# A change to a kernel

A Trainium2 kernel in raw Bass. Each change is traced through the code before it is run; then its result is given, and at the end why.

## The inputs

From the reference program:

~~~python
kernel_name = 'mk_adaln_d1_jaxref_r4_555c22'
~~~

The reference program's inputs, by name, type and shape:

~~~text
L0_attn_x: float32 [4, 512, 512]
L0_attn_Wq: float32 [512, 2048]
L0_attn_bq: float32 [2048]
L0_attn_Wk: float32 [512, 2048]
L0_attn_bk: float32 [2048]
L0_attn_Wv: float32 [512, 2048]
L0_attn_bv: float32 [2048]
L0_attn_Wo: float32 [2048, 512]
L0_attn_bo: float32 [512]
L0_ffn_gate_weight: float32 [8, 512]
L0_ffn_w_gate: float32 [8, 352, 512]
L0_ffn_w_up: float32 [8, 352, 512]
L0_ffn_w_down: float32 [8, 512, 352]
L0_ffn_sw_gate: float32 [704, 512]
L0_ffn_sw_up: float32 [704, 512]
L0_ffn_sw_down: float32 [512, 704]
L0_c: float32 [4, 512]
L0_wmod: float32 [512, 3072]
~~~

## The kernel

This version passes the check below. Parts that the changes do not touch are left out, as marked.

~~~python
from contextlib import ExitStack
import numpy as np
import concourse.bass as bass
from concourse import mybir
F32 = mybir.dt.float32
F32R = mybir.dt.float32r
I32 = mybir.dt.int32
U32 = mybir.dt.uint32
ALU = mybir.AluOpType
ACT = mybir.ActivationFunctionType
AX_X = mybir.AxisListType.X
P = 128
D = 512
DC = D // P
B = 4
T = 512
TT = T // P
NT = B * TT
N = B * T
H = 16
HP = H // 2
HD = H * P
NIT = HP * B
TRI = TT * (TT + 1) // 2 * P
E = 8
F = 352
FC = 3
FK = [P, P, F - 2 * P]
NX = E + 2
WG, WU, WD = 0, DC * F, 2 * DC * F
WE = 2 * DC * F + FC * D
NCH = 4 * NIT
CH = NX * WE // NCH
NSLOT = 2 * NT + E - 1
NB1 = 6
NB2 = NT - NB1
R0 = NT + NB1
Z0 = R0 + NSLOT
NJ = Z0 + NB2
NOH = 40
WGA = F + E
WUA = DC * WGA
WDA = WUA + DC * F
W0 = WE + DC * E
W1 = 2 * W0
MOD_PIECES = {1: 2, 3: 3, 5: 4, 9: 5}
MOD_STORES = {3: 2, 5: 3, 7: 4, 11: 5}
SCALE = float(1.0 / np.sqrt(np.float32(P)))
MASKED = -(2.0 ** 100)
EPS = 1e-5
assert CH * NCH == NX * WE and NSLOT % 2 == 1 and R0 % 2 == 0 and NB1 % 2 == 0 and F == sum(FK)
# ... lines 52 to 57 stand in the diff
PT_GROUPS = [[(0, 0)], [(1, 0), (3, (TT - 1) * P)], [(2, 0)]]
PT_AT = [0, T, 2 * T]
S_PARTS = [(0, 1), (2,), (3,)]
PT_LEN = [T, T, 2 * P]
COEFS = [("iota", NT * E), ("keep", E * NT), ("edges", E * NT), ("one_e", E), ("tiles", NSLOT * E),
         ("lane", P), ("slot_tile", NOH), ("token", NT)]
COEF_AT = {name: sum(w for _, w in COEFS[:i]) for i, (name, _) in enumerate(COEFS)}
COEF_W = sum(w for _, w in COEFS)
def coefficients():
    e, t, j = np.arange(E), np.arange(NT), np.arange(NSLOT)
    rows = {
        "iota": np.tile(e - E, NT),
        "keep": np.tile(t > 0, E),
        "edges": np.tile(P * t, E),
        "one_e": np.ones(E),
        "tiles": np.repeat(j, E),
        "lane": np.arange(P),
        "slot_tile": np.arange(NOH),
        "token": P * t,
    }
    flat = np.concatenate([np.asarray(rows[name], np.float32) for name, _ in COEFS])
    out = np.array(np.broadcast_to(flat, (P, COEF_W)))
    out[:, COEF_AT["token"]:COEF_AT["token"] + NT] += np.arange(P, dtype=np.float32)[:, None]
    return out
def adaln_layer(nc, x, wq, bq, wk, bk, wv, bv, wo, bo, gate_t, wexp, c_t, wmod, ident_in, causal_in,
                tri_in, coef_in, out):
    ctx = ExitStack()
    with ctx:
        def sem(name):
            return ctx.enter_context(nc.semaphore(name))
        def sbuf(scope, name, shape, dt=F32):
            return scope.enter_context(nc.sbuf_tensor(name, shape, dt))
# ... lines 90 to 93 left out
        wx_hi_d = dram("experts_hi", (P, NX * WE))
        wx_lo_d = dram("experts_lo", (P, NX * WE))
        rows_d = dram("ffn_rows", (N, D))
        y_d = dram("slot_results", (NSLOT * P, D))
        bank = [ctx.enter_context(nc.psum_tensor(f"bank{i}", [P, T], F32)) for i in range(8)]
# ... lines 99 to 138 left out
        wv_lo = sbuf(s2, "wv_lo", [P, DC, 2 * P], F32R)
        k_hi = sbuf(s2, "k_hi", [P, 2, T], F32R)
        k_lo = sbuf(s2, "k_lo", [P, 2, T], F32R)
        q_hi = sbuf(s2, "q_hi", [P, 2, T], F32R)
        q_lo = sbuf(s2, "q_lo", [P, 2, T], F32R)
        q_raw = sbuf(s2, "q_raw", [P, H, 64])
        wo_hi = sbuf(s2, "wo_hi", [P, 2, D], F32R)
        wo_lo = sbuf(s2, "wo_lo", [P, 2, D], F32R)
        v_hi = sbuf(s2, "v_hi", [P, TT, 2 * P], F32R)
        v_lo = sbuf(s2, "v_lo", [P, TT, 2 * P], F32R)
        o_hi = sbuf(s2, "o_hi", [P, 2, T], F32R)
        o_lo = sbuf(s2, "o_lo", [P, 2, T], F32R)
        prob = sbuf(s2, "prob", [P, 2, TRI])
        pt_hi = sbuf(s2, "pt_hi", [P, TRI], F32R)
        pt_lo = sbuf(s2, "pt_lo", [P, TRI], F32R)
        row_max = sbuf(s2, "row_max", [P, 2, TT])
        neg_max = sbuf(s2, "neg_max", [P, 2, TT])
        row_sum = sbuf(s2, "row_sum", [P, 2, TT])
        row_inv = sbuf(s2, "row_inv", [P, 2, TT])
        ch_raw = sbuf(s2, "ch_raw", [P, 2, CH])
        ch_hi = sbuf(s2, "ch_hi", [P, 2, CH], F32R)
        ch_lo = sbuf(s2, "ch_lo", [P, 2, CH], F32R)
        s2.close()
        s12.close()
        s3 = ExitStack()
        mods = sbuf(s3, "mods", [P, B, 4, D])
        s3a = ExitStack()
        lane_hot = sbuf(s3a, "lane_hot", [P, 2, NT, P], F32R)
        s3a.close()
        xr = sbuf(s3, "xr", [P, TT, D])
        h2 = sbuf(s3, "h2", [P, TT, D])
        xin = sbuf(s3, "xin", [P, 2, D])
# ... lines 171 to 179 stand in the diff
        sc = sbuf(s3, "sc", [P, NT, E])
# ... lines 181 to 188 stand in the diff
        ones = sbuf(s3, "ones", [P, P])
        oh1 = sbuf(s3, "oh1", [P, NT, E])
        oh2 = sbuf(s3, "oh2", [P, NT, E])
        hot = sbuf(s3, "hot", [P, NT, E])
        slot_base = sbuf(s3, "slot_base", [P, NT, E])
        cnt_et = sbuf(s3, "cnt_et", [P, E, NT])
        cum_et = sbuf(s3, "cum_et", [P, E, NT])
        over = sbuf(s3, "over", [P, E, NT])
        r1 = sbuf(s3, "r1", [P, 8, NT])
        e1 = sbuf(s3, "e1", [P, 4, E])
        pos_i = sbuf(s3, "pos_i", [P, 2, NT], U32)
        pos_b = sbuf(s3, "pos_bits", [P, 2, 2, NT], U32)
        pos_f = sbuf(s3, "pos_parts", [P, 2, 2, NT])
        tile_eq = sbuf(s3, "tile_eq", [P, 2, NT, NOH])
        tile_hot = sbuf(s3, "tile_hot", [P, 2, NT, NOH], F32R)
        ids = sbuf(s3, "slot_tokens", [P, NSLOT], U32)
        j_le = sbuf(s3, "j_le", [P, NSLOT, E])
# ... lines 206 to 211 stand in the diff
            a = coef[:, COEF_AT[name]:COEF_AT[name] + width]
            return a.rearrange(*dims[0:1], **dims[1]) if dims else a
        const_ld = sem("const_ld")
        c_ld = sem("c_ld")
        stage_ld = [sem(f"stage_ld{s}") for s in range(3)]
        x_ld = sem("x_ld")
        silu_c = sem("silu_c")
        mod_full = sem("mod_full")
        mod_ev = sem("mod_ev")
        mod_st = [sem("mod_st0"), sem("mod_st1")]
        modt_full = sem("modt_full")
        modc_ok = sem("modc_ok")
        wq_hi_ok = sem("wq_hi_ok")
        wq_ok = sem("wq_ok")
        dchain = sem("dve_chain")
        mh_ok = sem("minus_half_ok")
        split_hi = sem("split_hi")
        ln_chain = sem("ln_chain")
        ln_var = sem("ln_var")
        ln_seed = sem("ln_seed")
        xn_ok = sem("xn_ok")
        tx_full = sem("tx_full")
        hf_ok = sem("h_full_ok")
        hhi_ok = sem("h_hi_ok")
        hlo_ok = sem("h_lo_ok")
        q_full = sem("q_full")
        q_ev = sem("q_ev")
        q_st = [sem(f"q_st{s}") for s in range(4)]
        wk_ld = sem("wk_ld")
        wv_ld = sem("wv_ld")
        wo_ld = sem("wo_ld")
        wk_ok = sem("wk_ok")
        wv_ok = sem("wv_ok")
        wv_hi_ok = sem("wv_hi_ok")
        wo_ok = sem("wo_ok")
# ... lines 247 to 249 left out
        k_full = sem("k_full")
# ... lines 251 to 254 left out
        v_ok = sem("v_ok")
# ... lines 256 to 259 left out
        s_exp = sem("s_exp")
# ... lines 261 to 264 left out
        pt_ok = sem("pt_ok")
# ... lines 266 to 271 left out
        ch_ok = sem("ch_ok")
        ch_st = [sem("ch_st0"), sem("ch_st1")]
# ... lines 274 to 285 left out
        g_hi_ok = sem("g_hi_ok")
        h2_ok = sem("h2_ok")
        h2_st = sem("h2_st")
        g_ok = sem("g_ok")
# ... lines 290 to 334 left out
        def walk_steps(eng, step):
            step(0, 0, True, False)
            with eng.Fori(0, HP - 1) as p:
# ... lines 338 to 340 left out
            for b in range(1, B):
                step(HP - 1, b, False, b == B - 1)
# ... lines 343 to 353 left out
        load_at = {what: i for i, what in enumerate(loads)}
# ... lines 355 to 362 left out
        def _(sp):
            sp.dma_start(c_in[:, :, :], c_t.rearrange("(c p) b -> p c b", p=P)).then_inc(c_ld, 16)
            sp.dma_start(x_in, x_t[:, 0:TT, :]).then_inc(x_ld, 16)
            for i, (kind, m) in enumerate(loads[:-1]):
# ... lines 367 to 378 left out
                src = (wmod_v if kind == "mod" else wq_v)[:, :, m * D:(m + 1) * D]
                sp.dma_start(stage[i % 3], src).then_inc(stage_ld[i % 3], 16)
# ... lines 381 to 390 left out
                    sp.wait_ge(tx_full, b * TT + TT)
                    sp.dma_start(x_in, x_t[:, bass.ds((b + 1) * TT, TT), :]).then_inc(x_ld, 16)
                for j in range(H):
                    sp.wait_ge(q_ev, b * H + (j + 1))
                    sp.dma_start(q_v[:, bass.ds(b, 1), j, :], q_out[:, j % 4, :].unsqueeze(1))\
                      .then_inc(q_st[j % 4], 16)
                    if not more and j == 3:
                        sp.wait_ge(mod_full, 3)
                        i = len(loads) - 1
                        sp.dma_start(stage[i % 3], wmod_v[:, :, 5 * D:6 * D]).then_inc(stage_ld[i % 3], 16)
                    if not more and j in MOD_STORES:
                        store_mod(MOD_STORES[j])
            def store_mod(m):
                sp.wait_ge(mod_ev, m + 1)
                sp.dma_start(mod_d[:, m * D:(m + 1) * D], mod_row[:, m % 2, :]).then_inc(mod_st[m % 2], 16)
            with sp.Fori(0, B - 1) as b:
                q_rows(b, True)
            q_rows(B - 1, False)
            stage1_over(sp)
            def load_q(p, b):
                sp.dma_start(q_raw[:, :, :], q_v[:, b, :, bass.ds(p * 64, 64)]).then_inc(q_ld, 16)
            load_q(0, 0)
            for s in range(2):
                sp.dma_start(ch_raw[:, s, :], wexp[:, s * CH:(s + 1) * CH]).then_inc(ch_ld[s], 16)
            def load_mods(b):
                sp.wait_ge(v_full, (NIT - B + b) * 2 + 2)
                sp.dma_start(mods[:, b, :, :].rearrange("p k d -> p (k d)"),
                             mod_d[b:b + 1, 2 * D:6 * D].to_broadcast([P, 4 * D])).then_inc(mods_ld[b], 16)
            def load_xr(b):
                if b:
                    sp.wait_ge(x1_ok, b)
                sp.dma_start(xr[:, :, :], x_t[:, b * TT:(b + 1) * TT, :]).then_inc(xr_ld, 16)
# ... lines 423 to 431 stand in the diff
                    else:
                        to = slice(at + DC * E, end + DC * E)
                        sp.dma_start(w[:, to].bitcast(F32), wx_d[:, src]).then_inc(we_ld[k], 16)
# ... lines 435 to 442 stand in the diff
                if tail >= 0:
                    load_mods(tail)
                    load_xr(tail)
                if not last:
                    sp.wait_ge(q_ok, n * 2 + 2)
                    load_q(p if b < B - 1 else p + 1, (b + 1) % B)
                if b == 1 and not (isinstance(p, int) and p == HP - 1):
                    nxt = (p + 1) * 2 * P
                    sp.wait_ge(wk_ok, p + 1)
                    sp.dma_start(wk_raw[:, :, :], wk_v[:, :, bass.ds(nxt, 2 * P)]).then_inc(wk_ld, 16)
                    sp.wait_ge(wv_ok, p + 1)
                    sp.dma_start(wv_raw[:, :, :], wv_v[:, :, bass.ds(nxt, 2 * P)]).then_inc(wv_ld, 16)
                    sp.wait_ge(wo_ok, p + 1)
                    sp.dma_start(wo_raw[:, :, :], wo_v[:, bass.ds((p + 1) * 2, 2), :]).then_inc(wo_ld, 16)
                for q in range(4):
                    c, s = n * 4 + q, q % 2
                    sp.wait_ge(ch_ok, c + 1)
                    sp.dma_start(wx_hi_d[:, bass.ds(c * CH, CH)], ch_hi[:, s, :].bitcast(F32)).then_inc(ch_st[s], 16)
                    sp.dma_start(wx_lo_d[:, bass.ds(c * CH, CH)], ch_lo[:, s, :].bitcast(F32)).then_inc(ch_st[s], 16)
                    if not (last and q >= 2):
# ... lines 463 to 473 stand in the diff
                sp.wait_ge(mod_st[s], 3 * 16)
            walk_steps(sp, step)
            load_mods(3)
            load_xr(3)
            def load_w(e, s):
                sp.dma_start(w_hi[:, s * W1:s * W1 + WE].bitcast(F32), wx_hi_d[:, e * WE:(e + 1) * WE]).then_inc(w_ld[s], 16)
                sp.dma_start(w_lo[:, s * W1:s * W1 + WE].bitcast(F32), wx_lo_d[:, e * WE:(e + 1) * WE]).then_inc(w_ld[s], 16)
            store_h2(1)
            sp.wait_ge(wo_add, NIT * TT)
            for k in range(2):
                sp.wait_ge(ch_st[k], 16 * NCH)
            load_w(E + 1, 1)
            store_h2(2)
            store_h2(3)
            sp.wait_ge(y_full, NT)
            load_w(0, 0)
            sp.wait_ge(tab_ok, 1)
            def routed(r, k):
                n = r + R0
                nxt = sp.value_load(tab[0:1, 3, bass.ds(r, 1)], min_val=1, max_val=E + 1)
                load = [sp.value_load(tab[0:1, 4 + s, bass.ds(r, 1)], min_val=0, max_val=1) for s in range(2)]
                wait_apart(sp, (y_full, n))
                for s in range(2):
                    with sp.If(load[s]):
                        sp.dma_start(w_hi[:, s * W1:s * W1 + WE].bitcast(F32), wx_hi_d[:, bass.ds(nxt * WE, WE)])\
                          .then_inc(w_ld[s], 16)
                        sp.dma_start(w_lo[:, s * W1:s * W1 + WE].bitcast(F32), wx_lo_d[:, bass.ds(nxt * WE, WE)])\
                          .then_inc(w_ld[s], 16)
                if not (isinstance(r, int) and r == 0):
                    store_y(r - 1, (k + 1) % 2)
            def store_y(r, s):
                sp.wait_ge(y_ev, r + 1)
# ... lines 506 to 513 left out
            for i, t in enumerate(GATHER):
# ... lines 515 to 518 left out
        def _(pool):
# ... lines 520 to 530 left out
            def run(what, base):
                for k, (raw, hi, lo, waits, done) in enumerate(what):
# ... lines 533 to 535 left out
                    pool.tensor_tensor(lo, raw, hi.bitcast(F32), ALU.subtract).then_inc(done, 1)
            SPB = [7, 6, 7, 7]
            SPP = sum(SPB)
            def base_of(p, b):
                done = 3 + sum(SPB[:b])
                if isinstance(p, int) and p == HP - 1 and b == B - 1:
                    done -= 1
                return p * SPP + done
            run([(wk_raw[:, :, :], wk_hi[:, :, :], wk_lo[:, :, :], [(wk_ld, 16)], wk_ok)], 0)
# ... lines 545 to 548 left out
            def c_pre(b):
                def scaled(t):
                    a = acc[:, b * TT + t, :]
                    pool.wait_ge(wo_add, (NIT - B + b) * TT + t + 1)
# ... lines 553 to 574 left out
            def step(p, b, first, last):
# ... lines 576 to 578 left out
                at_end = isinstance(p, int) and p == HP - 1
                tail = b - 1 if at_end else -1
                for h in range(2):
                    if not last:
# ... lines 583 to 585 left out
                    if h == 0 and tail >= 1:
                        c_seed_of(tail - 1)
                    if h == 0 and tail >= 0:
                        c_pre(tail)
                if b == 0:
# ... lines 591 to 593 left out
                    run([(wo_raw[:, :, :], wo_hi[:, :, :], wo_lo[:, :, :], waits, wo_ok)], base + k)
                    k += 1
                for q in range(4):
                    c, s = n * 4 + q, q % 2
                    waits = [(ch_ld[s], n * 32 + (q // 2 + 1) * 16)]
                    if not (first and q < 2):
                        waits.append((ch_st[s], n * 64 + (q // 2) * 32))
                    run([(ch_raw[:, s, :], ch_hi[:, s, :], ch_lo[:, s, :], waits, ch_ok)], base + k)
                    k += 1
                if b == 2 and not at_end:
                    run([(wk_raw[:, :, :], wk_hi[:, :, :], wk_lo[:, :, :],
                                [(wk_ld, p * 16 + 32), (k_full, n * 2 + 4)], wk_ok)], base + k)
                    k += 1
                if b == 3 and not at_end:
                    run([(wv_raw[:, :, :], wv_hi[:, :, :], wv_lo[:, :, :],
                                [(wv_ld, p * 16 + 32), (v_full, n * 2 + 2)], wv_ok)], base + k)
# ... lines 610 to 612 left out
            pool.wait_ge(wo_add, NIT * TT)
# ... lines 614 to 668 left out
            for i, t in enumerate(GATHER):
                if i >= TT:
                    pool.wait_ge(f_ok, i - TT + 1)
                for c, rows in enumerate((xr, h2)):
# ... lines 673 to 677 left out
        def _(act):
# ... lines 679 to 707 left out
            def k_part(p, n, h):
                wait_apart(act, (k_full, n * 2 + (h + 1)))
# ... lines 710 to 712 left out
            k_part(0, 0, 1)
            def bias_rows(b):
                act.activation(acc[:, b * TT:(b + 1) * TT, :], bo_b[:, :].unsqueeze(1).to_broadcast([P, TT, D]),
                               ACT.Copy).then_inc(acc_ok, 1)
            def step(p, b, first, last):
                n = p * B + b
                def exps(i):
                    h, rows = i // 3, S_PARTS[i % 3]
                    if i % 3 == 0 and not first:
                        act.wait_ge(pt_full, n * 6 + (3 * h - 3))
                    act.wait_ge(s_neg, n * 6 + (i + 1))
                    for r in rows:
                        at = ROW_AT[r] - ROW_AT[rows[0]]
                        ins = act.activation(prob[:, h, ROW_AT[r]:ROW_AT[r] + (r + 1) * P],
                                             bank[2 + i % 2][:, at:at + (r + 1) * P], ACT.Exp,
                                             bias=neg_max[:, h, r:r + 1], scale=SCALE,
                                             accum_out=row_sum[:, h, r:r + 1])
                    ins.then_inc(s_exp, 1)
                def normalise(i):
                    h, rows = i // 3, S_PARTS[i % 3]
                    act.wait_ge(inv_ok, n * 6 + (i + 1))
                    for r in rows:
                        part = prob[:, h, ROW_AT[r]:ROW_AT[r] + (r + 1) * P]
                        ins = act.activation(part, part, ACT.Copy, scale=row_inv[:, h, r:r + 1])
                    ins.then_inc(p_ok, 1)
                def v_part(g):
                    if g == 0 and not first:
                        act.wait_ge(o_full, n * 2)
                    act.wait_ge(v_full, n * 2 + (g + 1))
                    act.activation(v_hi[:, 2 * g:2 * g + 2, :], bank[g][:, :].rearrange("p (i n) -> p i n", i=2),
                                   ACT.Copy).then_inc(v_hi_ok, 1)
                def pt_part(h, g):
# ... lines 745 to 751 stand in the diff
                    wait_apart(act, *free, (o_full, n * 2 + (h + 1)))
                    act.activation(o_hi[:, h, :], bank[6 + h][:, :], ACT.Identity,
                                   bias=bv_c[:, bass.ds(p * 2 + h, 1)]).then_inc(o_hi_ok, 1)
                pn = p if b < B - 1 else p + 1
                if first:
                    act.wait_ge(bo_ld, 16)
                    bias_rows(0)
                    v_part(0)
                    bias_rows(1)
                    v_part(1)
                exps(0)
                for i in range(1, 5):
                    exps(i)
                    normalise(i - 1)
                if not first:
                    v_part(0)
                exps(5)
                normalise(4)
                if not first:
                    v_part(1)
                if first:
                    bias_rows(2)
                pt_part(0, 0)
                pt_part(0, 1)
                normalise(5)
                if not last:
                    k_part(pn, n + 1, 0)
                if first:
                    bias_rows(3)
                pt_part(0, 2)
                o_part(0)
                if last:
                    act.wait_ge(v_full, NIT * 2)
# ... lines 785 to 790 left out
                if not last:
# ... lines 792 to 867 left out
        def _(pe):
            def mm3(dst, terms):
                k, last = 0, 3 * len(terms) - 1
                for sh, sl, mh_, ml in terms:
                    for a, m in ((sh, mh_), (sh, ml), (sl, mh_)):
                        ins = pe.matmul(dst, a, m, start=(k == 0), stop=(k == last))
# ... lines 874 to 929 left out
            def keys(n, pair, b, h, chunks):
                if chunks[0] == 0:
                    pe.wait_ge(wk_ok, pair + 1)
                    if not (isinstance(n, int) and n == 0):
                        pe.wait_ge(v_ok, n * 2 + (h - 1))
                for c in chunks:
                    for k, (a, m) in enumerate(((wk_hi, h_hi), (wk_hi, h_lo), (wk_lo, h_hi))):
                        ins = pe.matmul(bank[h][:, :], a[:, c, h * P:(h + 1) * P], m[:, b * DC + c, :],
                                        start=(c == 0 and k == 0), stop=(c == DC - 1 and k == 2))
                if chunks[-1] == DC - 1:
                    ins.then_inc(k_full, 1)
            for h in range(2):
                keys(0, 0, 0, h, range(DC))
            def out_tile(m, pair, i, after):
                if i == 0:
                    pe.wait_ge(wo_ok, pair + 1)
# ... lines 946 to 948 left out
                mm3(bank[(OUT_BANKS if isinstance(m, int) and m == NIT - 1 else OUT_BANKS[0:2] * 2)[i]][:, :],
                    [(o_hi[:, h, i * P:(i + 1) * P], o_lo[:, h, i * P:(i + 1) * P],
                      wo_hi[:, h, :], wo_lo[:, h, :]) for h in range(2)]).then_inc(wo_full, 1)
            def step(p, b, first, last):
                n = p * B + b
                def scores(i):
                    h, rows = i // 3, S_PARTS[i % 3]
                    if i % 3 == 0:
                        pe.wait_ge(k_ok, n * 2 + (h + 1))
                        pe.wait_ge(q_ok, n * 2 + (h + 1))
                    if not (first and i < 2):
                        pe.wait_ge(s_exp, n * 6 + (i - 1))
                    for r in rows:
                        w = (r + 1) * P
                        at = ROW_AT[r] - ROW_AT[rows[0]]
                        dst = bank[2 + i % 2][:, at:at + w]
                        for k, (a, m) in enumerate(((q_hi, k_hi), (q_hi, k_lo), (q_lo, k_hi))):
                            ins = pe.matmul(dst, a[:, h, r * P:w], m[:, h, 0:w], start=(k == 0), stop=(k == 2))
                    ins.then_inc(s_full, 1)
                def values(t):
                    g, i = t // 2, t % 2
                    if i == 0:
                        pe.wait_ge(wv_ok, p + 1)
                        if not first:
                            pe.wait_ge(wo_add, n * TT + (g - 1))
                        else:
                            pe.wait_ge(k_ok, g + 1)
                    rows = slice(t * P, (t + 1) * P)
                    ins = mm3(bank[g][:, i * 2 * P:(i + 1) * 2 * P],
                              [(h_hi[:, b * DC + c, rows], h_lo[:, b * DC + c, rows], wv_hi[:, c, :], wv_lo[:, c, :])
                               for c in range(DC)])
                    if i == 1:
                        ins.then_inc(v_full, 1)
                def turn(h, groups):
                    if groups[0] == 0:
# ... lines 984 to 995 stand in the diff
                    if not first:
                        pe.wait_ge(o_ok, n * 2 + (h - 1))
                    for g, blocks in enumerate(PT_GROUPS):
                        pe.wait_ge(pt_ok, n * 6 + (3 * h + g + 1))
                        pe.wait_ge(v_ok, n * 2 + (1 if g == 0 else 2))
                        for k, at in blocks:
                            w = (TT - k) * P
                            cols = slice(PT_AT[g] + at, PT_AT[g] + at + w)
                            vals = slice(h * P, (h + 1) * P)
                            for q, (a, m) in enumerate(((v_hi, pt_hi), (v_hi, pt_lo), (v_lo, pt_hi))):
                                ins = pe.matmul(bank[6 + h][:, k * P:T], a[:, k, vals], m[:, cols],
                                                start=(k == 0 and q == 0), stop=(g == 2 and q == 2))
                    ins.then_inc(o_full, 1)
                def project(i):
                    if not first:
                        free = [(k_ok, n * 2 + 1), (k_ok, n * 2 + 2), (wo_add, n * TT - 3), (wo_add, n * TT - 2)][i]
                        out_tile(n - 1, p if b > 0 else p - 1, i, free)
                def next_keys(h, chunks):
                    if not last:
                        keys(n + 1, p if b < B - 1 else p + 1, (b + 1) % B, h, chunks)
                if first:
                    for t in range(TT):
                        values(t)
                scores(0)
                scores(1)
                project(0)
                project(1)
                scores(2)
                project(2)
                scores(3)
                project(3)
                if not first:
                    values(0)
                scores(4)
                if not first:
                    values(1)
                scores(5)
                if not first:
# ... lines 1034 to 1039 stand in the diff
                weigh(0)
                turn(1, (0, 1))
                next_keys(1, range(1, DC - 1))
                turn(1, (2,))
                weigh(1)
                next_keys(1, (DC - 1,))
            walk_steps(pe, step)
            def turn_rows(n, s, rows_in):
                pe.wait_ge(*rows_in)
                if not (isinstance(n, int) and n == 0):
                    pe.wait_ge(xt_ok, n)
                for c in range(DC):
                    ins = pe.transpose(bank[2][:, c * P:(c + 1) * P], xin[:, s, c * P:(c + 1) * P], ident[:, :])
                ins.then_inc(xt_full, 1)
            def half(n, s, wofs, which, route):
                if which == 0:
                    pe.wait_ge(xt_ok, n + 1)
                if not (isinstance(n, int) and n == 0):
                    pe.wait_ge((silu_ok, mid_ok)[which], n)
                at = (WG, WUA if route else WU)[which]
                width = WGA if route and which == 0 else F
                mm3(bank[which][:, 0:width],
                    [(xt_hi[:, s, c, :], xt_lo[:, s, c, :], w_hi[:, wcol(wofs, at + c * width, width)],
                      w_lo[:, wcol(wofs, at + c * width, width)]) for c in range(DC)])\
                    .then_inc((gt_full, up_full)[which], 1)
            def wcol(wofs, at, width):
                if isinstance(wofs, int):
                    return slice(wofs + at, wofs + at + width)
                return bass.ds(wofs + at, width)
            def turn_mid(m, s):
                pe.wait_ge(mid_ok, m + 1)
                if not (isinstance(m, int) and m == 0):
                    pe.wait_ge(ht_ok, m)
                for f in range(FC):
                    ins = pe.transpose(bank[3][0:FK[f], f * P:(f + 1) * P],
                                       h_mid[:, s, f * P:f * P + FK[f]], ident[:, :])
                ins.then_inc(ht_full, 1)
            def down(m, s, wofs, free, at=WD):
                pe.wait_ge(ht_ok, m + 1)
                if free:
                    pe.wait_ge(*free)
                mm3(bank[4 + s][:, :],
                    [(ht_hi[0:FK[f], f, :], ht_lo[0:FK[f], f, :], w_hi[0:FK[f], wcol(wofs, at + f * D, D)],
                      w_lo[0:FK[f], wcol(wofs, at + f * D, D)]) for f in range(FC)]).then_inc(y_full, 1)
            def job(n, s, wofs, prev_ofs, route=False, prev=True, nxt=True, free=None, up_ld=None, prev_at=WD,
                    gathered=False):
                half(n, s, wofs, 0, route)
                if up_ld:
                    pe.wait_ge(*up_ld)
                if prev:
                    turn_mid(n - 1, 1 - s)
                half(n, s, wofs, 1, route)
                if nxt:
                    turn_rows(n + 1, 1 - s, loaded(n + 1, 1 - s, gathered))
                if prev:
                    down(n - 1, 1 - s, prev_ofs, free, prev_at)
            def loaded(m, s, gathered):
                if gathered or isinstance(m, int) and R0 <= m < Z0:
                    return xg_ld[s], (m - R0 - s) * 8 + 16
# ... lines 1099 to 1111 stand in the diff
            job(0, 0, 0, 0, route=True, prev=False, up_ld=(we_ld[1], 32))
            pe.wait_ge(we_ld[2], 32)
            job(1, 1, 0, 0, route=True, prev_at=WDA)
            job(2, 0, 0, 0, route=True, prev_at=WDA)
            job(3, 1, 0, 0, route=True, free=(y_gb, 1), prev_at=WDA)
            with pe.Fori(2, NT // 2) as j:
                for k in range(2):
                    job(j * 2 + k, k, 0, 0, route=True, free=(y_gb, j * 2 + (k - 2)), prev_at=WDA)
            pe.wait_ge(w_ld[1], 32)
            def slot_tokens(c):
                pe.wait_ge(tile_hot_ok, c + 1)
                for t in range(NT):
                    if t % (NT // 2) == 0:
                        pe.wait_ge(lane_hot_ok, c * 2 + t // (NT // 2) + 1)
                    ins = pe.matmul(bank[6][:, 0:NOH], lane_hot[:, c, t, :], tile_hot[:, c, t, :],
                                    start=(c == 0 and t == 0), stop=(c == 1 and t == NT - 1))
                if c == 1:
                    ins.then_inc(ids_full, 1)
            job(NT, 0, W1, 0, free=(y_gb, NT - 2), prev_at=WDA)
            pe.wait_ge(rt_hot, len(ROUTES))
            pe.wait_ge(ones_ok, 1)
            hot_cols = hot[:, :, :].rearrange("p t e -> p (t e)")
            pe.matmul(bank[7][:, 0:NT * E], tri[:, :], hot_cols, start=True, stop=True)
            pe.matmul(bank[7][:, NT * E:2 * NT * E], ones[:, :], hot_cols, start=True, stop=True)\
              .then_inc(rt_cnt, 1)
            for n in range(NT + 1, R0):
                job(n, n % 2, W1, W1, free=(y_gb, n - 2))
                if n in TOKENS_AT:
                    slot_tokens(TOKENS_AT.index(n))
            pe.wait_ge(tab_ok, 1)
            def read(row, r, most):
                return pe.value_load(tab[0:1, row, bass.ds(r, 1)], min_val=0, max_val=most)
            def offset(r):
                return read(0, r, 1) * W1
            def routed(j):
                for k in range(2):
                    r = j * 2 + k
                    n = r + R0
                    if k == 1:
                        was = at
                    at = offset(r)
                    if isinstance(j, int) and j == 0:
                        prev_ofs, free = W1 if k == 0 else was, (y_gb, n - 2)
# ... lines 1155 to 1158 left out
                    job(n, k, at, prev_ofs, free=free, gathered=True)
# ... lines 1160 to 1174 left out
        def _(dve):
# ... lines 1176 to 1180 left out
            def mod_piece(m):
# ... lines 1182 to 1185 left out
                src = bank[6][0:B, :]
                if m in (1, 4):
                    dve.tensor_scalar(dst, src, 1.0, None, ALU.add).then_inc(mod_ev, 1)
                elif m in (0, 3):
                    dve.tensor_copy(dst, src).then_inc(mod_ev, 1)
                else:
                    link(dve.tensor_scalar(mod_a[:, :], src, -1.0, None, ALU.mult))
                    link(dve.tensor_tensor(mod_a[:, :], mod_a[:, :], src, ALU.max))
                    link(dve.tensor_scalar(mod_a[:, :], mod_a[:, :], 0.25, None, ALU.max))
                    link(dve.tensor_scalar(mod_s[:, :], src, 0.0, 2.0, ALU.is_ge, ALU.mult))
# ... lines 1196 to 1229 left out
            def h_low(b, i):
                dve.wait_ge(hhi_ok, b * TT + (i + 1))
                to = (slice(None), bass.ds(b * DC, DC), slice(i * P, (i + 1) * P))
# ... lines 1233 to 1267 left out
            def low(dst, src, hi, bias, done):
                if bias is None:
                    dve.tensor_tensor(dst, src, hi.bitcast(F32), ALU.subtract).then_inc(done, 1)
                else:
                    dve.scalar_tensor_tensor(out=dst, in0=src, scalar=bias, in1=hi.bitcast(F32),
                                             op0=ALU.add, op1=ALU.subtract).then_inc(done, 1)
            def k_part(p, n, h):
                dve.wait_ge(k_hi_ok, n * 2 + (h + 1))
                low(k_lo[:, h, :], bank[h][:, :], k_hi[:, h, :], bk_c[:, bass.ds(p * 2 + h, 1)], k_ok)
# ... lines 1277 to 1279 left out
            dve.tensor_tensor(wv_lo[:, :, :], wv_raw[:, :, :], wv_hi[:, :, :].bitcast(F32), ALU.subtract)\
               .then_inc(wv_ok, 1)
            k_part(0, 0, 0)
            k_part(0, 0, 1)
            def step(p, b, first, last):
                n = p * B + b
                def maxima(i):
                    h, rows = i // 3, S_PARTS[i % 3]
                    dve.wait_ge(s_full, n * 6 + (i + 1))
                    if len(rows) == 2:
                        diag = bank[2 + i % 2][:, 0:3 * P].rearrange("p (k n) -> p k n", k=3)[:, 0:3:2, :]
                        mask = causal[:, :].unsqueeze(1).to_broadcast([P, 2, P])
                    else:
                        diag = bank[2 + i % 2][:, rows[0] * P:(rows[0] + 1) * P]
                        mask = causal[:, :]
                    dve.tensor_tensor(diag, diag, mask, ALU.add).then_inc(s_mask, 1)
                    dve.wait_ge(s_mask, n * 6 + (i + 1))
                    for r in rows:
                        at = ROW_AT[r] - ROW_AT[rows[0]]
                        ins = dve.tensor_reduce(row_max[:, h, r:r + 1], bank[2 + i % 2][:, at:at + (r + 1) * P],
                                                AX_X, ALU.max)
                    ins.then_inc(s_max, 1)
                    dve.wait_ge(s_max, n * 6 + (i + 1))
                    cols = slice(rows[0], rows[-1] + 1)
                    dve.tensor_scalar(neg_max[:, h, cols], row_max[:, h, cols], -SCALE, None,
                                      ALU.mult).then_inc(s_neg, 1)
                def invert(i):
                    h, rows = i // 3, S_PARTS[i % 3]
                    dve.wait_ge(s_exp, n * 6 + (i + 1))
                    cols = slice(rows[0], rows[-1] + 1)
                    dve.reciprocal(row_inv[:, h, cols], row_sum[:, h, cols]).then_inc(inv_ok, 1)
                def v_part(g):
                    dve.wait_ge(v_hi_ok, n * 2 + (g + 1))
                    low(v_lo[:, 2 * g:2 * g + 2, :], bank[g][:, :].rearrange("p (i n) -> p i n", i=2),
                        v_hi[:, 2 * g:2 * g + 2, :], None, v_ok)
# ... lines 1315 to 1321 stand in the diff
                def add(i):
                    if not first:
                        add_out(n - 1, (b - 1) % B, i)
                norm2 = isinstance(p, int) and p == HP - 1 and b >= 2
                pn = p if b < B - 1 else p + 1
                if first:
                    v_part(0)
                    v_part(1)
                maxima(0)
                maxima(1)
                add(0)
                invert(0)
                add(1)
                if norm2:
                    c_stats(b - 2, 0)
                maxima(2)
                invert(1)
                if norm2:
                    c_stats(b - 2, 1)
                add(2)
                if norm2:
                    c_stats(b - 2, 2)
                maxima(3)
                invert(2)
                add(3)
                invert(3)
                if norm2:
                    c_stats(b - 2, 3)
                    c_moments(b - 2)
                maxima(4)
                if not first:
                    v_part(0)
                maxima(5)
# ... lines 1355 to 1360 left out
                if not last:
# ... lines 1362 to 1365 left out
                if norm2 and not last:
# ... lines 1367 to 1370 left out
                if norm2 and not last:
                    c_rows(b - 2, 1)
                pt_part(1, 2)
                if norm2 and not last:
                    c_rows(b - 2, 2)
                o_part(1)
                if not last:
                    k_part(pn, n + 1, 1)
                if norm2 and not last:
# ... lines 1380 to 1382 left out
            def add_out(m, b, i):
                dve.wait_ge(wo_full, m * TT + (i + 1))
                t = b * TT + i
                src = bank[(OUT_BANKS if isinstance(m, int) and m == NIT - 1 else OUT_BANKS[0:2] * 2)[i]]
                dve.tensor_tensor(acc[:, t, :], acc[:, t, :], src[:, :], ALU.add).then_inc(wo_add, 1)
# ... lines 1388 to 1409 left out
            dve.tensor_copy(g_hi[:, :, :], g_raw[:, :, :]).then_inc(g_hi_ok, 1)
            dve.wait_ge(g_hi_ok, 1)
            dve.tensor_tensor(g_lo[:, :, :], g_raw[:, :, :], g_hi[:, :, :].bitcast(F32), ALU.subtract)\
                .then_inc(g_ok, 1)
            def xt_part(n, s):
                dve.wait_ge(xt_hi_ok, n + 1)
                low(xt_lo[:, s], bank[2][:, :].rearrange("p (c n) -> p c n", c=DC), xt_hi[:, s], None, xt_ok)
# ... lines 1417 to 1444 left out
            add_out(NIT - 1, B - 1, 0)
            xt_part(0, 0)
            for i in range(1, TT):
                add_out(NIT - 1, B - 1, i)
# ... lines 1449 to 1551 left out
            def lanes(c, half_):
                tiles = slice(half_ * (NT // 2), (half_ + 1) * (NT // 2))
# ... lines 1554 to 1659 left out
def _experts(w_gate, w_up, w_down, sw_gate, sw_up, sw_down):
    out = np.zeros((P, NX, WE), w_gate.dtype)
    for e in range(NX):
        if e < E:
            g, u, d = w_gate[e], w_up[e], w_down[e]
        else:
            part = slice((e - E) * F, (e - E + 1) * F)
            g, u, d = sw_gate[part], sw_up[part], sw_down[:, part]
        for at, w in ((WG, g), (WU, u)):
            out[:, e, at:at + DC * F] = w.T.reshape(DC, P, F).transpose(1, 0, 2).reshape(P, DC * F)
        rows = np.zeros((FC * P, D), d.dtype)
        rows[:F] = d.T
        out[:, e, WD:] = rows.reshape(FC, P, D).transpose(1, 0, 2).reshape(P, FC * D)
    return out.reshape(P, NX * WE)
# ... lines 1674 to 1700 left out
~~~

## The check

Each version is built for the chip and then run in the instruction-level simulator with its race detector on. The run must end, and the outputs must be finite and agree with the reference within bounds. A version can fail by a data race, a semaphore race, a deadlock, NaN or inf, wrong values, a read of memory that it has not written, or a refusal by the build. The simulator fills memory that was never written with NaN and refuses most reads of bytes that still belong to an earlier tile.

## Change 1, to the kernel above

~~~diff
--- before.py
+++ after.py
@@ -52,6 +52,9 @@
 GATHER = [t for k in range(NB1) for t in (NB1 + k, k)] + list(range(2 * NB1, NT))
 TOKENS_AT = [NT + 2, NT + 3]
 C_SEED = 5
+def pt_bank(h, g, last):
+    return (2, 3, 0)[g] if last and h == 1 else 4 + g % 2
+E_STORED = -(-(E + 1) * WE // (2 * CH))
 OUT_BANKS = [0, 1, 6, 7]
 ROUTES = [slice(0, NT - TT), slice(NT - TT, NT)]
 ROW_AT = [r * (r + 1) // 2 * P for r in range(TT)]
@@ -171,9 +174,8 @@
         xt_hi = sbuf(s3, "xt_hi", [P, 2, DC, P], F32R)
         xt_lo = sbuf(s3, "xt_lo", [P, 2, DC, P], F32R)
         y_sb = sbuf(s3, "y_sb", [P, 2, D])
-        g_raw = sbuf(s3, "g_raw", [P, DC, E])
-        tri = sbuf(s3, "tri", [P, P])
-        coef = sbuf(s3, "coef", [P, COEF_W])
+        w_hi = sbuf(s3, "w", [P, W1 + W0 + WE], F32R)
+        w_lo = w_hi[:, W0:]
         gate_s = sbuf(s3, "gate_s", [P, 2, F])
         h_mid = sbuf(s3, "h_mid", [P, 2, F])
         lg = sbuf(s3, "lg", [P, NT, E])
@@ -181,8 +183,6 @@
         ra = sbuf(s3, "ra", [P, NT, E])
         rb = sbuf(s3, "rb", [P, NT, E])
         top_w = sbuf(s3, "top_w", [P, 2, NT])
-        w_hi = sbuf(s3, "w", [P, W1 + W0 + WE], F32R)
-        w_lo = w_hi[:, W0:]
         ht_hi = sbuf(s3, "ht_hi", [P, FC, P], F32R)
         ht_lo = sbuf(s3, "ht_lo", [P, FC, P], F32R)
         sign = sbuf(s3, "sign", [1, 1])
@@ -206,6 +206,10 @@
         j_f = sbuf(s3, "j_f", [P, 6, NSLOT + 1])
         j_u = sbuf(s3, "j_u", [P, 3, NSLOT], U32)
         tab = sbuf(s3, "tab", [P, 6, NSLOT], I32)
+        sbuf(s3, "apart", [P, 352])
+        g_raw = sbuf(s3, "g_raw", [P, DC, E])
+        tri = sbuf(s3, "tri", [P, P])
+        coef = sbuf(s3, "coef", [P, COEF_W])
         s3.close()
         g_hi, g_lo = (w[:, 0:WUA].rearrange("p (c n) -> p c n", c=DC)[:, :, F:WGA] for w in (w_hi, w_lo))
         def cf(name, width, *dims):
@@ -423,9 +427,9 @@
             def store_h2(b):
                 sp.wait_ge(h2_ok, b * TT + TT)
                 sp.dma_start(rows_t[:, b * TT:(b + 1) * TT, :], h2[:, :, :]).then_inc(h2_st, 16)
-            def load_shared(k, at, end):
-                src = slice(E * WE + at, E * WE + end)
-                for w, wx_d in ((w_hi, wx_hi_d), (w_lo, wx_lo_d)):
+            def load_shared(w, wx_d):
+                for k, (at, end) in enumerate(((WG, WU), (WU, WD), (WD, WE))):
+                    src = slice(E * WE + at, E * WE + end)
                     if k == 0:
                         sp.dma_start(w[:, 0:WUA].bitcast(F32).rearrange("p (c n) -> p c n", c=DC)[:, :, 0:F],
                                      wx_d[:, src].rearrange("p (c n) -> p c n", c=DC)).then_inc(we_ld[k], 16)
@@ -435,8 +439,13 @@
             def step(p, b, first, last):
                 n = p * B + b
                 tail = b - 1 if isinstance(p, int) and p == HP - 1 else -1
-                if tail == 2:
-                    sp.wait_ge(wk_ok, HP)
+                if last:
+                    for done in (wk_ok, wv_ok, wo_ok):
+                        sp.wait_ge(done, HP)
+                    sp.wait_ge(k_full, NIT * 2)
+                    for k in range(2):
+                        sp.wait_ge(ch_st[k], 32 * E_STORED)
+                    load_shared(w_hi, wx_hi_d)
                     sp.dma_start(g_raw[:, :, :], gate_t.rearrange("(c p) e -> p c e", p=P)).then_inc(c3_ld, 16)
                     sp.dma_start(tri[:, :], tri_in).then_inc(c3_ld, 16)
                     sp.dma_start(coef[:, :], coef_in).then_inc(c3_ld, 16)
@@ -463,11 +472,7 @@
                         sp.dma_start(ch_raw[:, s, :], wexp[:, bass.ds((c + 2) * CH, CH)]).then_inc(ch_ld[s], 16)
                     if last and q == 2:
                         sp.wait_ge(v_full, NIT * 2)
-                        for k in range(2):
-                            sp.wait_ge(ch_st[k], 16 * (NCH - 4))
-                        load_shared(0, WG, WU)
-                        load_shared(1, WU, WD)
-                        load_shared(2, WD, WE)
+                        load_shared(w_lo, wx_lo_d)
                 if tail == 1:
                     store_h2(0)
             for s in range(2):
@@ -745,7 +750,7 @@
                     if g == 0 and not (first and h == 0):
                         act.wait_ge(o_full, n * 2 + h)
                     act.wait_ge(pt_full, n * 6 + (3 * h + g + 1))
-                    act.activation(pt_hi[:, PT_AT[g]:PT_AT[g] + PT_LEN[g]], bank[4 + g % 2][:, 0:PT_LEN[g]],
+                    act.activation(pt_hi[:, PT_AT[g]:PT_AT[g] + PT_LEN[g]], bank[pt_bank(h, g, last)][:, 0:PT_LEN[g]],
                                    ACT.Copy).then_inc(pt_hi_ok, 1)
                 def o_part(h):
                     free = [(wo_full, n * TT)] if h == 0 and not first else []
@@ -984,12 +989,15 @@
                         pe.wait_ge(p_ok, n * 6 + (3 * h + 3))
                     for g in groups:
                         blocks = PT_GROUPS[g]
-                        if not (first and h == 0 and g < 2):
+                        if last and h == 1:
+                            if g == 2:
+                                pe.wait_ge(v_ok, n * 2 + 1)
+                        elif not (first and h == 0 and g < 2):
                             pe.wait_ge(pt_ok, n * 6 + (3 * h + (1 if g == 2 else 0)))
                         for k, at in blocks:
                             for r in range(k, TT):
                                 ins = pe.transpose(
-                                    bank[4 + g % 2][:, at + (r - k) * P:at + (r - k + 1) * P],
+                                    bank[pt_bank(h, g, last)][:, at + (r - k) * P:at + (r - k + 1) * P],
                                     prob[:, h, ROW_AT[r] + k * P:ROW_AT[r] + (k + 1) * P], ident[:, :])
                         ins.then_inc(pt_full, 1)
                 def weigh(h):
@@ -1034,6 +1042,12 @@
                     values(2)
                     values(3)
                 turn(0, (0, 1))
+                if last:
+                    turn(0, (2,))
+                    turn(1, (0, 1, 2))
+                    weigh(0)
+                    weigh(1)
+                    return
                 next_keys(0, range(DC))
                 turn(0, (2,))
                 next_keys(1, (0,))
@@ -1099,13 +1113,12 @@
                 if isinstance(m, int) and m >= Z0:
                     return xin_ld[s], R0 * 8 + (m - Z0) // 2 * 16 + 16
                 return xin_ld[s], (m - s) * 8 + 16
-            pe.wait_ge(s_exp, NIT * 6)
+            pe.wait_ge(pt_ok, NIT * 6)
             turn_rows(0, 0, loaded(0, 0, False))
             out_tile(NIT - 1, HP - 1, 0, (v_ok, 2 * NIT - 1))
             out_tile(NIT - 1, HP - 1, 1, (v_ok, 2 * NIT))
             out_tile(NIT - 1, HP - 1, 2, None)
             out_tile(NIT - 1, HP - 1, 3, None)
-            pe.wait_ge(pt_ok, NIT * 6)
             pe.wait_ge(wo_add, NIT * TT - 2)
             pe.wait_ge(g_ok, 1)
             pe.wait_ge(we_ld[0], 32)
@@ -1315,7 +1328,7 @@
                 def pt_part(h, g):
                     dve.wait_ge(pt_hi_ok, n * 6 + (3 * h + g + 1))
                     cols = slice(PT_AT[g], PT_AT[g] + PT_LEN[g])
-                    low(pt_lo[:, cols], bank[4 + g % 2][:, 0:PT_LEN[g]], pt_hi[:, cols], None, pt_ok)
+                    low(pt_lo[:, cols], bank[pt_bank(h, g, last)][:, 0:PT_LEN[g]], pt_hi[:, cols], None, pt_ok)
                 def o_part(h):
                     dve.wait_ge(o_hi_ok, n * 2 + (h + 1))
                     low(o_lo[:, h, :], bank[6 + h][:, :], o_hi[:, h, :], bv_c[:, bass.ds(p * 2 + h, 1)], o_ok)
~~~

### Trace

1. The hunks, in order.
 - New `pt_bank(h, g, last)` and `E_STORED`.
 - `w_hi`/`w_lo` move up to directly after `y_sb`. `g_raw`, `tri`, `coef` move to the end of s3, behind a 352-float pad `apart`.
 - SP: `load_shared` takes one half (hi or lo) over all three pieces. The hi load and the three c3 loads go out at the start of the last step, behind `wk_ok`, `wv_ok`, `wo_ok`, `k_full` and `ch_st`. The lo load goes out at q == 2.
 - ACT, DVE and PE use `pt_bank` in the last step; head 1 uses banks 2, 3, 0.
 - PE: the last step runs all turns, then both `weigh` calls, then returns. The wait on `pt_ok` replaces the one on `s_exp` before `turn_rows(0, ...)`.

2. `E_STORED`. DC*F = 1408, WE = 2816 + 1536 = 4352, CH = 10*4352/128 = 340. (E+1)*WE = 39168, and divided by 680 this rounds up to 58. 58 chunks per parity are chunks 0..115, or 39440 columns, which covers expert 8. Each chunk adds 2*16 to its `ch_st`, so 32*58 = 1856 is the right unit.
 Could later increments meet the wait? Pool waits for `n * 64 + (q // 2) * 32` before each split. SP waited for `ch_ok` of the 62nd chunk of each parity, so 61 chunks (1952) had already landed. The order is established before the wait; closed.

3. Banks of the last step. `turn(1, ...)` writes banks 2 and 3, which held scores(4) and scores(5). It first waits for `pe.wait_ge(p_ok, n * 6 + (3 * h + 3))`, which is n*6+6. `normalise(5)` follows `exps(5)` on ACT, and `exps(5)` follows the maxima through `s_neg`. Both readers are finished.
 Bank 0 held values 0 and 1. `pe.wait_ge(v_ok, n * 2 + 1)` comes after the DVE read for `v_lo`, which itself follows the ACT read. Closed.

4. Is there a cycle? PE now needs `normalise(5)` before `weigh(0)`. ACT has it before `pt_part(0, 2)`, which `weigh(0)` needed already. ACT `pt_part(1, 0)` waits for `o_full` n*2+1, given by `weigh(0)`, which does not need any head-1 evacuation. `weigh(1)` then waits for `pt_ok` n*6+4..6. The order of `pt_full` increments is unchanged: (0,0), (0,1), (0,2), (1,0), (1,1), (1,2). The early `return` skips only `next_keys` calls guarded by `if not last`. No cycle.

5. After the loop, `turn_rows(0)` writes bank 2 and `out_tile` 0 writes bank 0. `pe.wait_ge(pt_ok, NIT * 6)` now precedes both, so the last DVE reads of banks 2, 3 and 0 are done. By the Trainium skill's PSUM page, engines must be kept apart per bank and quadrant; these waits do that.

6. SP waiting early: `k_full` = 64 comes from `next_keys(1, (DC-1,))` in step 30. q for step 31 was issued in SP step 30. The eighth `wk_ok` and `wv_ok` come from p = 6; `wo_ok` comes at b = 0 of p = 7. None needs a later SP action.

7. What does `w_hi` now cover? s3 starts with mods 32768, xr 8192, h2 8192, xin 4096, xt_hi 4096, xt_lo 4096 and y_sb 4096, together 65536 bytes. That matches `h_hi` and `h_lo`, at 32 KiB each. Offsets below count from there.
 `w_hi` slot 0 is 4384 floats, bytes 0..17536. The waits name the three raw buffers and the readers of `wk_hi`/`wk_lo`: five buffers of 4096 bytes, 20480. `w_lo` slot 0 is 17536..35072: the rest of `wk_lo`, `wv_hi`, `wv_lo`, `k_hi`, part of `k_lo`. Its load waits for `v_full` = NIT*2. `values(3)` comes after `scores(5)` on PE, and the Trainium skill's TensorE page states that matmuls complete in program order. The k reads are therefore finished. Closed on this layout. The declarations before `wv_lo` are left out, so their order is inferred from these waits.

8. Do `g_raw`, `tri` and `coef` lie clear of live s2 memory? They are loaded at the start of step 31, while the chunk buffers still run.
 s3 side, from offset 0: w 70016; gate_s and h_mid 5632, at 75648; lg, sc, ra, rb 2048 and top_w 128, at 77824; ht pair 3072, at 80896; sign 4, ones 512, oh1/oh2/hot/slot_base 2048, at 83460; cnt_et/cum_et/over 1536, r1 512, e1 128, at 85636; pos_i 128, pos_b 256, pos_f 256, at 86276; tile_eq and tile_hot 10240, at 96516; ids 156, j_le 1248, j_f 960, j_u 468, tab 936, at 100284; apart 1408, at 101692. Rounding sizes to 32 gives 101760.
 s2 side: wk_raw, wv_raw, wo_raw, wk_hi, wk_lo, wv_hi, wv_lo at 4096 each, 28672; k, q, q_raw, wo, v, o (eleven of 4096), 73728; prob 10240, 83968; pt pair 10240, 94208; four row arrays 128, 94336; ch_raw 97056, ch_hi 99776, ch_lo 102496.
 On this sum `ch_lo[:, 1, :]` occupies 101136..102496 and `g_raw` begins near 101760. `g_raw`, `tri` and the first bytes of `coef` fall on its tail.

9. Would that overlap be ordered? In step 31 Pool writes `ch_lo[:, 1, :]` at q = 1 and q = 3, waiting only on `ch_ld` and `ch_st`. SP issues `sp.dma_start(tri[:, :], tri_in)` before that step's `ch_ok` waits, and `ch_st` >= 32*58 does not cover these chunks. The waits named here do not order the c3 DMA against the Pool write at q = 1. The Trainium skill's DMA page says DMAs on one queue are not ordered against each other.

10. Can the sum be smaller? Extra small tensors in s12 or s2 only raise the s2 end. It falls below 101760 only if one of the seven 4 KiB buffers lies outside s12 and s2. Lines 99 to 138 would decide that and are left out. The new waits on all three raws for a 17536-byte load argue that they lie there.

11. SBUF total: s3 grows by 1408 bytes to about 171400; acc adds 32768. The rest of the persistent total cannot be formed, and the growth is small.

12. Weighing: banks, turns, counts and the early weight load close on printed waits. The placement of the c3 block does not: `apart` appears about 736 bytes short of the end of `ch_lo`, so Pool writes in the last step fall on bytes of the c3 block. The forecast is a data race, held with reserve because part of the s2 layout is unseen.

Verdict before the run: it fails with a data race (chance of passing: 45 in 100).

### Result

The version failed with a data race.

~~~text
RaceCondition: Single-core race (core 0)
WRITE(ch_lo) without proper synchronization with prior op READ(g_raw) which is DVE instruction #1537, but this WRITE is only synchronized with DVE instructions through #1517.
Prior Instruction I-10822 : DVE TensorTensor wait:S[g_hi_ok]>=1 out=[dt.float32r@w_set+4736:[[17504, 128], [360, 4], [1, 8]]] in=[dt.float32@g_raw_set:[[32, 128], [1, 32]], dt.float32@w_set+352:[[17504, 128], [360, 4], [1, 8]]] op=AluOpType.subtract  update:S[g_ok]++1
Current Instruction I-1619 :  PL TensorTensor wait:S[split_hi]>=213 out=[dt.float32r@ch_lo_set+340:[[680, 128], [1, 340]]] in=[dt.float32@ch_raw_set+340:[[680, 128], [1, 340]], dt.float32@ch_hi_set+340:[[680, 128], [1, 340]]] op=AluOpType.subtract  update:S[ch_ok]++1
~~~

## Trying a fix

Steps 8 and 9 found it: Pool's WRITE(ch_lo) at +340 is slot 1, and DVE #1537's READ(g_raw) shares its bytes. The slot is 1360 bytes and `g_raw` 128, so 1488 more bytes (`apart` 724 instead of 352) clear any overlap.

~~~diff
--- before.py
+++ after.py
@@ -207,5 +207,5 @@
         j_u = sbuf(s3, "j_u", [P, 3, NSLOT], U32)
         tab = sbuf(s3, "tab", [P, 6, NSLOT], I32)
-        sbuf(s3, "apart", [P, 352])
+        sbuf(s3, "apart", [P, 724])
         g_raw = sbuf(s3, "g_raw", [P, DC, E])
         tri = sbuf(s3, "tri", [P, P])
~~~

On step 8's sum `g_raw` now begins near 103248, past the end of `ch_lo` at 102496, and `tri` and `coef` follow it. The early loads stay and no count moves. The new risk is space: s3 grows by 1488 bytes, and part of the persistent total is left out. A second overlap, such as `w` against a live buffer in the unseen layout, may also have been hidden. Both seem less likely than a pass. Chance of passing: 82 in 100.

The patched version passed the check.

The pass bears out the missing padding: the patch cures the fault, keeps the early loads and gives up only SBUF space. The patched version was not run on a chip. It does not show how many bytes were needed, as the layout behind the sum is partly left out. "s3 grows by 1488 bytes" is false under step 8's rounding: 724 floats take 2912 bytes, so the growth is 1504. The check reported no other fault.

## Why change 1 failed

The deciding rule, from the message, is that accesses by two engines to the same bytes, at least one of them a write, need an ordering. Before the change `g_raw`, `tri` and `coef` stood directly after `y_sb`, on the step's layout far from the chunk buffers, and their loads waited for `wk_ok`. A chip could be harmed too: the code lets Pool overwrite gate weights. That outcome was not run.

The trace in hindsight. The forecast was right. Step 8 decided it: its end of 102496 and start of 101760 recount correctly.

Step 9 is false in "waiting only on `ch_ld` and `ch_st`": the message shows the `ch_lo` write also waiting for `split_hi`. Step 9 named the c3 DMA against Pool; the reported pair is DVE's read of `g_raw` against a Pool write, over the same overlap.

Steps 7, 8 and 10 rested on declarations left out; the message settles that `ch_lo` and `g_raw` share bytes. The patched version keeps the bank, turn and weight-load changes of steps 3 to 7, so those doubts close for the simulator.

To carry over. When a change loads a later scope's buffers while an earlier scope's buffers are still read or written, add up both layouts in bytes, with rounding. Check that each early-loaded buffer lies clear of every buffer still in use, or that a wait orders the accesses to the bytes that they share.
